# A change to a kernel

A Trainium2 kernel in raw Bass. Each change is traced through the code before it is run; then its result is given, and at the end why.

## The inputs

From the reference program:

~~~python
kernel_name = 'mk_recurrent_d1_jaxref_r8_88a42d'
~~~

The reference program's inputs, by name, type and shape:

~~~text
L0_attn_hidden_states: float32 [8, 512, 256]
L0_attn_Wq: float32 [256, 32, 64]
L0_attn_bq: float32 [32, 64]
L0_attn_Wk: float32 [256, 8, 64]
L0_attn_bk: float32 [8, 64]
L0_attn_Wv: float32 [256, 8, 64]
L0_attn_bv: float32 [8, 64]
L0_attn_Wo: float32 [32, 64, 256]
L0_attn_bo: float32 [256]
L0_attn_sinks: float32 [32]
L0_ffn_weight: float32 [256, 256]
L0_ffn_weight_scale: float32 []
L0_ffn_bias: float32 [256]
~~~

## The kernel

This version passes the check below. Parts that the changes do not touch are left out, as marked.

~~~python
from contextlib import ExitStack
import numpy as np
import concourse.bass as bass
import concourse.mybir as mybir
F32 = mybir.dt.float32
F32R = mybir.dt.float32r
BF16 = mybir.dt.bfloat16
U32 = mybir.dt.uint32
ALU = mybir.AluOpType
ACT = mybir.ActivationFunctionType
AX = mybir.AxisListType
P = 128
BATCH, SEQ, M = 8, 512, 256
HEADS, KV, D = 32, 8, 64
GROUP = HEADS // KV
TILES = SEQ // P
KT = M // P
HALF = D // 2
QUAD = P // HALF
QUADS = KV // QUAD
STEPS = BATCH * KV
NR = 2 * GROUP
DV = D + 1
V_SLOTS = KV + 1
W_K, W_V, W_Q = 0, QUADS * 2 * P, QUADS * 2 * P + KV * D
W_ALL = W_Q + KV * 2 * P
WINDOW = 128
WAVELENGTH = 150000.0
SCALE = D ** -0.25
LN_EPS = 1e-5
FP8_MAX, SCALE_EPS = 448.0, 1e-7
MASKED = -1e30
LOWEST = -3e38
EXPONENT_BITS = 0x7F800000
FP8_MIN_NORMAL = 2.0 ** -6
ROUND_TO_4_BITS = 1.5 * 2.0 ** 20
NP = 6
SIGMOID_LOWEST = -87.0
CHUNK = 1536
W_CHUNKS, O_CHUNKS = 2 * KT, 4
N_CHUNKS = W_CHUNKS + O_CHUNKS + 1
FIRST_CHUNKS = KT
Q_IN = 16 * 3 * GROUP
K_IN = 16 * 6
BLOCKS = [[k for k in (t - 1, t + 1, t) if 0 <= k < TILES] for t in range(TILES)]
FIRST = [sum(len(b) for b in BLOCKS[:t]) for t in range(TILES + 1)]
CUT = [sum(len(b) - 1 for b in BLOCKS[:t]) for t in range(TILES + 1)]
NB, NCUT = FIRST[-1], CUT[-1]
def upto(eng, sem, count):
    if count > 0:
        eng.wait_ge(sem, count)
def stand_apart(eng, passed):
    eng.sem_inc(passed, 1)
def back(step, q, n):
    return (step, q - n) if q >= n else (step - 1, q - n + TILES)
def real(step):
    return 0 <= step < STEPS
def window(q):
    k0 = max(q - 1, 0)
    return k0, (min(q + 1, TILES - 1) - k0 + 1) * P
# ... lines 61 to 74 left out
def gated_window_attention(nc, x, w_all, b_q, b_k, b_v, w_o, b_o, sinks, w_ffn, w_scale, b_ffn, rope_cos, rope_sin,
# ... lines 76 to 78 left out
    with ExitStack() as ctx:
        def sb(name, shape, dt):
            return ctx.enter_context(nc.sbuf_tensor(name, shape, dt))
# ... lines 82 to 120 left out
        q_odd = sb("q_odd", [P, SEQ], F32)
        q_first = sb("q_first", [P, SEQ], F32)
        q_second = sb("q_second", [P, SEQ], F32)
        q_first_hi = sb("q_first_hi", [P, SEQ], F32)
        q_second_hi = sb("q_second_hi", [P, SEQ], F32)
        k_first = sb("k_first", [P, SEQ], F32)
        k_second = sb("k_second", [P, SEQ], F32)
        k_first_hi = sb("k_first_hi", [P, SEQ], F32)
        k_second_hi = sb("k_second_hi", [P, SEQ], F32)
        qT_full = sb("qT_full", [P, 2, GROUP, SEQ], F32R)
        qT_high = sb("qT_high", [P, 2, GROUP, SEQ], F32R)
        kT_high = sb("kT_high", [P, 3, SEQ], F32R)
        kT_low = sb("kT_low", [P, 3, SEQ], F32R)
        v = sb("v", [P, V_SLOTS, TILES, DV], F32)
        neg_parts = sb("neg_parts", [P, 2, 2, NR], F32R)
        own_rows = sb("own_rows", [NR, GROUP], F32)
        junk = sb("junk", [P, 2, 3 * P], BF16)
        row_max = sb("row_max", [P, 2, 2, GROUP], F32)
        neg_max = sb("neg_max", [P, 2, GROUP], F32)
        sink_arg = sb("sink_arg", [P, 2, 2, GROUP], F32)
        sink_exp = sb("sink_exp", [P, 2, TILES, GROUP], F32)
        stage = sb("stage", [P, 2 * CHUNK], F32)
        prob = stage[:, 0:NP * GROUP * P].rearrange("p (s n) -> p s n", s=NP)
        den = sb("den", [P, GROUP], F32)
        rden = sb("rden", [P, GROUP], F32)
        o_norm = sb("o_norm", [P, GROUP, D], F32)
        oT_hi = sb("oT_hi", [P, 2, KT * P], F32R)
        oT_lo = sb("oT_lo", [P, 2, KT * P], F32R)
        def bank(name):
            return ctx.enter_context(nc.psum_tensor(name, [P, 512], F32))
        ring = [bank(f"ring{i}") for i in range(3)]
        score = [bank(f"score{i}") for i in range(2)]
        pv_bank = bank("pv_bank")
        acc = [bank(f"acc{i}") for i in range(2)]
        pv = pv_bank[:, 0:GROUP * DV].rearrange("p (h d) -> p h d", h=GROUP)
        def sem(name):
            return ctx.enter_context(nc.semaphore(name))
        s_const_in = sem("const_in")
        s_id_memset = sem("id_memset")
        s_id_ready = sem("id_ready")
        s_rows_self = sem("rows_self")
        s_ones_ready = sem("ones_ready")
        s_w_hi_done = sem("w_hi_done")
        s_w_lo_done = sem("w_lo_done")
        s_w_scaled = sem("w_scaled")
        s_x_got = sem("x_got")
        s_x_odd_got = sem("x_odd_got")
        s_x_even_got = sem("x_even_got")
        s_res_got = sem("res_got")
        s_out_put = sem("out_put")
        s_ln_bn = sem("ln_bn")
        s_ln_stat = sem("ln_stat")
        s_ln_eps = sem("ln_eps")
        s_ln_rstd = sem("ln_rstd")
        s_xn_done = sem("xn_done")
        s_ln_done = sem("ln_done")
# ... lines 177 to 218 left out
        s_max_turned_pe = sem("max_turned_pe")
        s_max_rows_done = sem("max_rows_done")
        s_max_pe = sem("max_pe")
        s_max_done = sem("max_done")
# ... lines 223 to 238 left out
        stage_in = [ctx.enter_context(nc.semaphore(f"stage_in{j}")) for j in range(2)]
# ... lines 240 to 251 left out
        FFN_CHUNK = W_CHUNKS
        def staged(n):
            width = chunks[n][1].shape[-1]
            return stage[:, (n % 2) * CHUNK:(n % 2) * CHUNK + width]
        def first_x(m):
            if m == 0:
                return x_in, s_x_got, 16
            return (gate, s_x_odd_got, 16 * (m // 2 + 1)) if m % 2 else (x_res, s_x_even_got, 16 * (m // 2))
        @block.sync
        def _(sp):
            def load_x(m):
                if m >= 3:
                    sp.wait_ge(s_ln_done, m - 1)
                buf, got, _ = first_x(m)
                sp.dma_start(buf[:, :, :], x_t[m]).then_inc(got, 16)
            def load_chunk(n):
                if n >= 2:
                    sp.wait_ge(s_w_lo_done, n - 1)
                sp.dma_start(staged(n), chunks[n][0]).then_inc(stage_in[n % 2], 16)
            def keys_in(t):
                quad, r = t // QUAD, slice(t % QUAD * HALF, (t % QUAD + 1) * HALF)
                sp.wait_ge(s_k_lo, 2 * quad + 2)
                upto(sp, s_score_pe, NB * (t - 2))
                upto(sp, s_kT_in, K_IN * t)
                for row, part in ((0, k_first_hi), (HALF, k_second_hi), (D, k_first_hi), (D + HALF, k_second_hi)):
                    sp.dma_start(kT_high[row:row + HALF, t % 3, :].bitcast(F32), part[r, :]).then_inc(s_kT_in, 16)
                for row, part in ((0, k_first), (HALF, k_second)):
                    sp.dma_start(kT_low[row:row + HALF, t % 3, :].bitcast(F32), part[r, :]).then_inc(s_kT_in, 16)
            def queries_in(a, row, low, high, ready, done):
                sp.wait_ge(ready, a + 1)
                upto(sp, s_score_pe, NB * (a - 1))
                upto(sp, done, Q_IN * a)
                for h in range(GROUP):
                    r = slice(h * HALF, (h + 1) * HALF)
                    sp.dma_start(qT_full[row:row + HALF, a % 2, h, :].bitcast(F32), low[r, :]).then_inc(done, 16)
                    sp.dma_start(qT_full[D + row:D + row + HALF, a % 2, h, :].bitcast(F32), high[r, :]) \
                        .then_inc(done, 16)
                    sp.dma_start(qT_high[row:row + HALF, a % 2, h, :].bitcast(F32), high[r, :]).then_inc(done, 16)
            def result(n, j):
                sp.wait_ge(s_fin_done, n * 2 + j + 1)
                sp.dma_start(out_t[n][:, 2 * j:2 * j + 2, :], x_res[:, 2 * j:2 * j + 2, :]).then_inc(s_out_put, 16)
            def step(it):
                n, k = it // KV, it % KV
                t, a = it + 2, it + 2
                if real(t) and t % QUAD:
                    keys_in(t)
                if k == 0 and n >= 1:
                    result(n - 1, 0)
                if real(t) and t % QUAD == 0:
                    keys_in(t)
                if real(a):
                    queries_in(a, 0, q_first, q_first_hi, s_first_lo, s_qT_first_in)
                    queries_in(a, HALF, q_second, q_second_hi, s_second_lo, s_qT_second_in)
                if k == 0 and n >= 1:
                    result(n - 1, 1)
                if it == 0:
                    sp.wait_ge(s_xq_done, 2)
                    sp.dma_start(x_in[:, :, :], x_t[1]).then_inc(s_x_got, 16)
                if k == 2 and 0 <= n < BATCH:
                    if n == 0:
                        sp.wait_ge(s_ln_done, BATCH)
                    else:
                        sp.wait_ge(s_out_put, 32 * n)
                    sp.dma_start(x_res[:, :, :], x_t[n]).then_inc(s_res_got, 16)
                if k == KV - 1 and 0 <= n < BATCH - 2:
                    sp.wait_ge(s_xq_done, 2 * n + 4)
                    sp.dma_start(x_in[:, :, :], x_t[n + 2]).then_inc(s_x_got, 16)
            load_x(0)
            load_chunk(0)
            load_chunk(1)
            for dst, src in consts:
                sp.dma_start(dst, src).then_inc(s_const_in, 16)
            load_x(1)
            load_x(2)
# ... lines 326 to 329 left out
                if m + 1 < N_CHUNKS:
                    load_chunk(m + 1)
                if m == 5:
                    step(-2)
            for it in range(-1, STEPS + 1):
                step(it)
            sp.wait_ge(s_out_put, 32 * BATCH)
        @block.gpsimd
        def _(pool):
            nc.gpsimd.memset(ident[:, :], 0.0).then_inc(s_id_memset, 1)
            nc.gpsimd.memset(mask[:, :], 0.0).then_inc(s_id_memset, 1)
            nc.gpsimd.memset(eps[:, :], LN_EPS).then_inc(s_id_memset, 1)
            nc.gpsimd.memset(minus_half[:, :], -0.5).then_inc(s_id_memset, 1)
            nc.gpsimd.memset(v[:, :, :, :], 1.0).then_inc(s_id_memset, 1)
            nc.gpsimd.memset(ones[:, :], 1.0).then_inc(s_ones_ready, 1)
            nc.gpsimd.memset(own_rows[:, :], 1.0).then_inc(s_id_memset, 1)
            pool.wait_ge(s_id_memset, 6)
            nc.gpsimd.affine_select(out=ident[:, :], in_=ident[:, :], compare_op=ALU.not_equal, fill=1.0, base=0,
                                    pattern=[[-1, P]], channel_multiplier=1).then_inc(s_id_ready, 1)
            nc.gpsimd.affine_select(out=own_rows[:, :], in_=own_rows[:, :], compare_op=ALU.is_ge, fill=0.0, base=0,
                                    pattern=[[-2, GROUP]], channel_multiplier=1).then_inc(s_rows_self, 1)
            pool.wait_ge(s_rows_self, 1)
            nc.gpsimd.affine_select(out=own_rows[:, :], in_=own_rows[:, :], compare_op=ALU.is_ge, fill=0.0, base=1,
                                    pattern=[[2, GROUP]], channel_multiplier=-1).then_inc(s_id_ready, 1)
            nc.gpsimd.affine_select(out=mask[:, 0:P], in_=mask[:, 0:P], compare_op=ALU.is_ge, fill=MASKED, base=0,
                                    pattern=[[1, P]], channel_multiplier=-1).then_inc(s_id_ready, 1)
            nc.gpsimd.affine_select(out=mask[:, 2 * P:], in_=mask[:, 2 * P:], compare_op=ALU.is_ge, fill=MASKED,
                                    base=0, pattern=[[-1, P]], channel_multiplier=1).then_inc(s_id_ready, 1)
            def rstd_of(i):
                pool.wait_ge(s_ln_stat, i + 1)
                nc.gpsimd.tensor_tensor(var_eps[:, :], moments[:, :, 1], eps[:, :], ALU.add).then_inc(s_ln_eps, 1)
                pool.wait_ge(s_ln_eps, i + 1)
                nc.gpsimd.tensor_tensor(rstd[:, :], var_eps[:, :], minus_half[:, :], ALU.pow).then_inc(s_ln_rstd, 1)
            def turn_even(a):
                pool.wait_ge(s_even_done, a + 1)
                upto(pool, s_qT_first_in, Q_IN * a)
                upto(pool, s_qT_second_in, Q_IN * a)
                nc.gpsimd.tensor_tensor(q_first[:, :], q_even[:, :], cos[:, :], ALU.mult).then_inc(s_rope, 1)
                nc.gpsimd.tensor_tensor(q_second[:, :], q_even[:, :], sin[:, :], ALU.mult).then_inc(s_rope, 1)
            def turn_odd(a):
                pool.wait_ge(s_odd_done, a + 1)
                nc.gpsimd.tensor_tensor(q_second_hi[:, :], q_odd[:, :], sin[:, :], ALU.mult).then_inc(s_rope, 1)
                pool.wait_ge(s_rope, 6 * a + 3)
                nc.gpsimd.tensor_tensor(q_first[:, :], q_first[:, :], q_second_hi[:, :], ALU.subtract) \
                    .then_inc(s_rope, 1)
            def turn_rest(a):
                nc.gpsimd.tensor_tensor(q_odd[:, :], q_odd[:, :], cos[:, :], ALU.mult).then_inc(s_rope, 1)
                pool.wait_ge(s_rope, 6 * a + 5)
                nc.gpsimd.tensor_tensor(q_second[:, :], q_second[:, :], q_odd[:, :], ALU.add).then_inc(s_rope, 1)
            def first_low(a):
                pool.wait_ge(s_first_hi, a + 1)
                nc.gpsimd.tensor_tensor(q_first[:, :], q_first[:, :], q_first_hi[:, :], ALU.subtract) \
                    .then_inc(s_first_lo, 1)
            def second_low(a):
                pool.wait_ge(s_second_hi, a + 1)
                nc.gpsimd.tensor_tensor(q_second[:, :], q_second[:, :], q_second_hi[:, :], ALU.subtract) \
                    .then_inc(s_second_lo, 1)
            def keys_sum(quad):
                pool.wait_ge(s_k_turned, 4 * quad + 4)
                nc.gpsimd.tensor_tensor(k_first[:, :], k_first[:, :], k_first_hi[:, :], ALU.subtract) \
                    .then_inc(s_k_summed, 1)
                nc.gpsimd.tensor_tensor(k_second[:, :], k_second[:, :], k_second_hi[:, :], ALU.add) \
                    .then_inc(s_k_summed, 1)
            def keys_low(quad):
                pool.wait_ge(s_k_hi, 2 * quad + 2)
                nc.gpsimd.tensor_tensor(k_first[:, :], k_first[:, :], k_first_hi[:, :], ALU.subtract) \
                    .then_inc(s_k_lo, 1)
                nc.gpsimd.tensor_tensor(k_second[:, :], k_second[:, :], k_second_hi[:, :], ALU.subtract) \
                    .then_inc(s_k_lo, 1)
            def finish(n, j):
                pool.wait_ge(s_gated, n * 2 + j + 1)
                pool.wait_ge(s_res_got, 16 * n + 16)
                nc.gpsimd.tensor_tensor(x_res[:, 2 * j:2 * j + 2, :], x_res[:, 2 * j:2 * j + 2, :],
                                        gate[:, 2 * j:2 * j + 2, :], ALU.add).then_inc(s_fin_done, 1)
            def cut(c, q):
                for n, k in enumerate(BLOCKS[q]):
                    if k == q:
                        continue
                    pool.wait_ge(s_exp_done, NB * c + FIRST[q] + n + 1)
                    sign = 1 if k > q else -1
                    pr = prob[:, q % 2 * 3 + n, :].rearrange("p (h n) -> p h n", h=GROUP)
                    stand_apart(pool, s_pool_passed)
                    nc.gpsimd.affine_select(out=pr, in_=pr, compare_op=ALU.is_ge, fill=0.0, base=0,
                                            pattern=[[0, GROUP], [sign, P]], channel_multiplier=-sign) \
                        .then_inc(s_cut_done, 1)
            def step(it):
# ... lines 416 to 440 left out
                    if k == 0 and n >= 1 and q in (1, 3):
                        finish(n - 1, q // 2)
            rstd_of(0)
            rstd_of(1)
            for it in range(-2, STEPS + 1):
                step(it)
        @block.scalar
        def _(act):
            def chunk_high(n):
                act.wait_ge(stage_in[n % 2], 16 * (n // 2 + 1))
                if n == FFN_CHUNK:
                    act.wait_ge(s_const_in, 16 * len(consts))
                    nc.scalar.activation(staged(n), staged(n), ACT.Copy, scale=scale_w[:, 0:1]).then_inc(s_w_scaled, 1)
                    act.wait_ge(s_w_scaled, 1)
                nc.scalar.activation(chunks[n][1], staged(n), ACT.Copy).then_inc(s_w_hi_done, 1)
            act.wait_ge(s_id_ready, 4)
            nc.scalar.activation(ident_b[:, :], ident[:, :], ACT.Copy).then_inc(s_id_ready, 1)
            nc.scalar.activation(ident_r[:, :], ident[:, :], ACT.Copy).then_inc(s_id_ready, 1)
            def x_high(m, k):
                act.wait_ge(s_xT_pe, m * KT + k + 1)
                nc.scalar.activation(xT_hi[:, k, :], ring[2 - k][:, :], ACT.Copy).then_inc(s_xT_hi_done, 1)
            def xq_turned(m, k):
                act.wait_ge(s_xqT_pe, m * KT + k + 1)
                nc.scalar.activation(xqT[:, k, :], ring[2 - k][:, :], ACT.Copy).then_inc(s_xqT_done, 1)
            def scale_x(m):
                act.wait_ge(s_inv_ready, 1)
                act.wait_ge(s_xn_done, m + BATCH if m else 1)
                act.wait_ge(s_xT_pe, m * KT + KT)
                nc.scalar.activation(x_in[:, :, :], x_in[:, :, :], ACT.Copy, scale=inv_scale[:, 0:1]) \
                    .then_inc(s_x_scaled, 1)
            def ffn_exp(n, j):
                act.wait_ge(s_ffn_clamped, n * 2 + j + 1)
                nc.scalar.activation(ffn_e[:, :, :], ffn_e[:, :, :], ACT.Exp, scale=-1.0) \
                    .then_inc(s_ffn_exp, 1)
            def exps(c, q, n):
                act.wait_ge(s_score_pe, NB * c + FIRST[q] + n + 1)
                nc.scalar.activation(prob[:, q % 2 * 3 + n, :], score[(FIRST[q] + n) % 2][:, :], ACT.Exp) \
                    .then_inc(s_exp_done, 1)
            def even_out(a):
                act.wait_ge(s_q_pe, 2 * a + 1)
                upto(act, s_rope, 6 * (a - 1) + 2)
                nc.scalar.activation(q_even[:, :], ring[1][:, :], ACT.Identity,
                                     bias=q_bias[:, a % KV * 2:a % KV * 2 + 1]).then_inc(s_even_done, 1)
            def odd_out(a):
                act.wait_ge(s_q_pe, 2 * a + 2)
                upto(act, s_rope, 6 * a)
                nc.scalar.activation(q_odd[:, :], ring[1][:, :], ACT.Identity,
                                     bias=q_bias[:, a % KV * 2 + 1:a % KV * 2 + 2]).then_inc(s_odd_done, 1)
            def first_high(a):
                act.wait_ge(s_rope, 6 * a + 4)
                nc.scalar.activation(q_first_hi[:, :].bitcast(F32R), q_first[:, :], ACT.Copy).then_inc(s_first_hi, 1)
            def second_high(a):
                act.wait_ge(s_rope, 6 * a + 6)
                nc.scalar.activation(q_second_hi[:, :].bitcast(F32R), q_second[:, :], ACT.Copy) \
                    .then_inc(s_second_hi, 1)
            def keys_high(quad):
                act.wait_ge(s_k_summed, 2 * quad + 2)
                nc.scalar.activation(k_first_hi[:, :].bitcast(F32R), k_first[:, :], ACT.Copy).then_inc(s_k_hi, 1)
                nc.scalar.activation(k_second_hi[:, :].bitcast(F32R), k_second[:, :], ACT.Copy).then_inc(s_k_hi, 1)
            def max_rows(s, pair):
                act.wait_ge(s_max_turned_pe, 2 * s + pair + 1)
                for h in range(GROUP):
                    last = nc.scalar.activation(qT_high[D:D + NR, s % 2, h, pair * 2 * P:(pair + 1) * 2 * P],
                                                ring[2][0:NR, 0:2 * P], ACT.Copy, scale=own_rows[:, h:h + 1])
                last.then_inc(s_max_rows_done, 1)
                nc.scalar.activation(sink_exp[:, s % 2, 2 * pair:2 * pair + 2, :], sink_arg[:, pair, :, :], ACT.Exp) \
                    .then_inc(s_sink_done, 1)
            def o_high(c, q):
                act.wait_ge(s_oT_pe, TILES * c + q + 1)
                nc.scalar.activation(oT_hi[:, q % 2, :], ring[2][:, 0:KT * P], ACT.Copy).then_inc(s_oT_hi_done, 1)
            def step(it):
                n, k = it // KV, it % KV
                a, b = it + 2, it + 1
                quad = 2 * n + 1 + k // 4
                for q in range(TILES):
                    fill = (it + 2) * TILES + q
                    other = chunk_at(n, k, q)
                    if it == 0 and q == 0:
                        scale_x(0)
                        act.wait_ge(s_w_lo_done, N_CHUNKS)
                    if q == 0 and real(a):
                        even_out(a)
# ... lines 523 to 545 left out
                    if q == 1 and k in (2, 6) and quad < BATCH * QUADS:
                        keys_high(quad)
                    if it < 0 and fill + FIRST_CHUNKS < N_CHUNKS:
                        chunk_high(fill + FIRST_CHUNKS)
                    if (k, q) in ((2, 0), (4, 0)) and 0 <= n < BATCH:
                        ffn_exp(n, k // 2 - 1)
# ... lines 552 to 560 left out
        def _(dve):
            def statistics(buf, tiles):
                for t in tiles:
                    nc.vector.bn_stats(stats[:, t, :], buf[:, t, :]).then_inc(s_ln_bn, 1)
            def moments_of(i):
                upto(dve, s_xn_done, i)
                for t in range(TILES):
                    dve.wait_ge(s_ln_bn, TILES * i + t + 1)
                    stand_apart(dve, s_dve_passed)
                    last = nc.vector.bn_aggr(moments[:, t, :], stats[:, t, :])
                last.then_inc(s_ln_stat, 1)
            def normalise(i, buf, tiles):
                dve.wait_ge(s_ln_rstd, i + 1)
                for t in tiles:
                    last = nc.vector.tensor_scalar(buf[:, t, :], buf[:, t, :], moments[:, t, 0:1], rstd[:, t:t + 1],
                                                   ALU.subtract, ALU.mult)
                if TILES - 1 in tiles:
                    last.then_inc(s_xn_done, 1)
            def measure(m):
                dve.wait_ge(s_xn_done, m + 1)
                buf, _, _ = first_x(m)
                nc.vector.tensor_reduce(absmax[:, m:m + 1], buf[:, :, :], AX.XY, ALU.max,
                                        apply_absolute_value=True).then_inc(s_ln_done, 1)
            def chunk_low(n):
                dve.wait_ge(s_w_hi_done, n + 1)
                _, hi, lo = chunks[n]
                nc.vector.tensor_tensor(lo, staged(n), hi.bitcast(F32), ALU.subtract).then_inc(s_w_lo_done, 1)
            def exponents(m, j):
                dve.wait_ge(s_x_scaled, m + 1)
                if j:
                    dve.wait_ge(s_xq_done, 2 * m + 1)
                val, big = x_in[:, 2 * j:2 * j + 2, :], ffn_e[:, :, :]
                nc.vector.tensor_scalar(big.bitcast(U32), val.bitcast(U32), EXPONENT_BITS, None,
                                        ALU.bitwise_and).then_inc(s_quant_self, 1)
                dve.wait_ge(s_quant_self, 6 * m + 3 * j + 1)
                nc.vector.tensor_scalar(big, big, FP8_MIN_NORMAL, ROUND_TO_4_BITS, ALU.max, ALU.mult) \
                    .then_inc(s_quant_self, 1)
            def quantise(m, j):
                val, big = x_in[:, 2 * j:2 * j + 2, :], ffn_e[:, :, :]
                dve.wait_ge(s_quant_self, 6 * m + 3 * j + 2)
                nc.vector.tensor_tensor(val, val, big, ALU.add).then_inc(s_quant_self, 1)
                dve.wait_ge(s_quant_self, 6 * m + 3 * j + 3)
                upto(dve, s_xqT_pe, KT * m)
                nc.vector.tensor_tensor(xq[:, 2 * j:2 * j + 2, :], val, big, ALU.subtract).then_inc(s_xq_done, 1)
            def x_low(m, k):
                dve.wait_ge(s_xT_hi_done, KT * m + k + 1)
                nc.vector.tensor_tensor(xT_lo[:, k, :], ring[2 - k][:, :], xT_hi[:, k, :].bitcast(F32),
                                        ALU.subtract).then_inc(s_xT_lo_done, 1)
            def ffn_bias_on(n, j):
                upto(dve, s_fin_done, (n - 1) * 2 + j + 1)
                dve.wait_ge(s_ffn_pe, n * 2 + j + 1)
                nc.vector.tensor_tensor(gate[:, 2 * j:2 * j + 2, :],
                                        ring[2][:, :].rearrange("p (t m) -> p t m", t=2),
                                        ffn_bias[:, :].rearrange("p (a m) -> p a m", a=1)
                                        .broadcast_to([P, 2, M]), ALU.add).then_inc(s_ffn_z, 1)
            def ffn_clamp(n, j):
                dve.wait_ge(s_ffn_z, n * 2 + 2)
                dve.wait_ge(s_xq_done, n * 2 + 2)
                upto(dve, s_gate_done, n * 2 + j)
                nc.vector.tensor_scalar(ffn_e[:, :, :], gate[:, 2 * j:2 * j + 2, :], SIGMOID_LOWEST, None,
                                        ALU.max).then_inc(s_ffn_clamped, 1)
            def ffn_one_more(n, j):
                dve.wait_ge(s_ffn_exp, n * 2 + j + 1)
                nc.vector.tensor_scalar(ffn_e[:, :, :], ffn_e[:, :, :], 1.0, None, ALU.add).then_inc(s_ffn_sum, 1)
            def ffn_invert(n, j, part):
                if part == 0:
                    dve.wait_ge(s_ffn_sum, n * 2 + j + 1)
                e = ffn_e[:, part // 2, part % 2 * P:(part % 2 + 1) * P]
                nc.vector.reciprocal(e, e).then_inc(s_ffn_inverse, 1)
            def ffn_gate(n, j):
                dve.wait_ge(s_ffn_inverse, n * 8 + j * 4 + 4)
                pair = gate[:, 2 * j:2 * j + 2, :]
                nc.vector.tensor_tensor(pair, pair, ffn_e[:, :, :], ALU.mult).then_inc(s_gate_done, 1)
            def gated(n, j):
                if j == 0:
                    dve.wait_ge(s_gate_done, n * 2 + 2)
                dve.wait_ge(s_wo_pe, (n + 1) * TILES * KV - TILES + 2 + 2 * j)
                pair = gate[:, 2 * j:2 * j + 2, :]
                sums = ffn_e[:, :, :]
                nc.vector.tensor_tensor(sums, acc[j][:, :].rearrange("p (t m) -> p t m", t=2),
                                        out_bias[:, :].rearrange("p (a m) -> p a m", a=1).broadcast_to([P, 2, M]),
                                        ALU.add).then_inc(s_fin_read, 1)
                dve.wait_ge(s_fin_read, n * 2 + j + 1)
                nc.vector.tensor_tensor(pair, sums, pair, ALU.mult).then_inc(s_gated, 1)
            def keys_turn(quad, odd):
                dve.wait_ge(s_k_pe, 2 * quad + odd + 1)
                b = k_bias[:, quad % QUADS * 2 + odd:quad % QUADS * 2 + odd + 1]
                if odd:
                    parts = ((k_first_hi, sin), (k_second_hi, cos))
                else:
                    upto(dve, s_kT_in, K_IN * QUAD * quad)
                    parts = ((k_first, cos), (k_second, sin))
                for dst, turn in parts:
                    nc.vector.scalar_tensor_tensor(dst[:, :], ring[1][:, :], b, turn[:, :], ALU.add, ALU.mult) \
                        .then_inc(s_k_turned, 1)
            def values(m, t):
                dve.wait_ge(s_v_pe, TILES * m + t + 1)
                last = KV - 1 + m % 2
                nc.vector.tensor_tensor(v[:, 0:KV - 1, t, 0:D],
                                        ring[1][:, 0:(KV - 1) * D].rearrange("p (g d) -> p g d", d=D),
                                        v_bias[:, 0:(KV - 1) * D].rearrange("p (g d) -> p g d", d=D), ALU.add)
                nc.vector.tensor_tensor(v[:, last, t, 0:D], ring[1][:, (KV - 1) * D:], v_bias[:, (KV - 1) * D:],
                                        ALU.add).then_inc(s_v_done, 1)
            def maximum(b, q, h):
                dve.wait_ge(s_max_pe, TILES * GROUP * b + GROUP * q + h + 1)
                if q % 2 == 0 and h == 0:
                    upto(dve, s_neg_done, 2 * b + q // 2 - 2 + 1)
                k0, cols = window(q)
                m0 = (k0 - q + 1) * P
                stand_apart(dve, s_dve_passed)
                nc.vector.tensor_tensor_reduce(junk[:, h % 2, 0:cols], ring[h % 2][:, 0:cols], mask[:, m0:m0 + cols],
                                               1.0, LOWEST, ALU.add, ALU.max,
                                               row_max[:, q // 2, q % 2, h:h + 1]).then_inc(s_max_done, 1)
            def negated(s, pair):
                g, i = s % KV, 2 * s + pair
                dve.wait_ge(s_max_done, TILES * GROUP * s + 2 * GROUP * (pair + 1))
                upto(dve, s_sink_done, i - 1)
                n_s = neg_sink[:, g * GROUP:(g + 1) * GROUP].rearrange("p (a h) -> p a h", a=1) \
# ... lines 679 to 701 left out
            def o_low(c, q):
                dve.wait_ge(s_oT_hi_done, TILES * c + q + 1)
                nc.vector.tensor_tensor(oT_lo[:, q % 2, :], ring[2][:, 0:KT * P], oT_hi[:, q % 2, :].bitcast(F32),
                                        ALU.subtract).then_inc(s_oT_lo_done, 1)
            def largest():
                dve.wait_ge(s_ln_done, BATCH)
                nc.vector.tensor_reduce(amax[:, :], absmax[:, :], AX.X, ALU.max).then_inc(s_amax_done, 1)
                dve.wait_ge(s_amax_pe, 1)
                nc.vector.tensor_reduce(scale_row[:, 0:1], ring[2][0:1, 0:P], AX.X, ALU.max).then_inc(s_amax_self, 1)
                dve.wait_ge(s_amax_self, 1)
                nc.vector.tensor_scalar(scale_row[:, 1:2], scale_row[:, 0:1], 1.0 / FP8_MAX, SCALE_EPS, ALU.mult,
                                        ALU.max).then_inc(s_amax_self, 1)
                dve.wait_ge(s_amax_self, 2)
                nc.vector.reciprocal(scale_row[:, 2:3], scale_row[:, 1:2]).then_inc(s_amax_self, 1)
                dve.wait_ge(s_scale_pe, 1)
                nc.vector.tensor_copy(inv_scale[:, :], ring[2][:, 0:1]).then_inc(s_inv_ready, 1)
            def beside(it, n, k, q):
                m = n + 1
                fill = (it + 2) * TILES + q
                if it < 0:
# ... lines 722 to 726 left out
                    if 3 <= fill + 2 <= BATCH:
                        measure(fill + 1)
                    if fill == BATCH - 1:
                        largest()
                    return
# ... lines 732 to 761 left out
            def step(it):
                n, k = it // KV, it % KV
                b = it + 1
                for q in range(TILES):
                    fill = (it + 2) * TILES + q
                    other = chunk_at(n, k, q)
                    if q == 0 and real(it):
# ... lines 769 to 777 left out
                        elif other[0] == "x":
                            x_low(other[1], 0)
                            x_low(other[1], 1)
                    for h in range(GROUP):
                        if h == GROUP - 1 and real(back(it, q, 2)[0]):
                            o_low(*back(it, q, 2))
                        if real(b):
                            maximum(b, q, h)
                    if real(back(it, q, 1)[0]):
                        normalised(*back(it, q, 1))
                    if it < 0 and fill + 2 < BATCH:
                        normalise(fill + 2, first_x(fill + 2)[0], range(TILES))
                    if it < 0 and fill + FIRST_CHUNKS < N_CHUNKS:
                        chunk_low(fill + FIRST_CHUNKS)
            nc.vector.memset(kT_low[D:D + 32, :, :].bitcast(F32), 1.0).then_inc(s_ones_ready, 1)
            dve.wait_ge(s_x_got, 16)
            statistics(x_in, range(TILES))
            moments_of(0)
            normalise(0, x_in, range(TILES))
            measure(0)
            chunk_low(0)
            x_low(0, 0)
            x_low(0, 1)
            chunk_low(1)
            dve.wait_ge(s_const_in, 16 * len(consts))
            nc.vector.tensor_scalar(neg_sink[:, :], neg_sink[:, :], -1.0, None, ALU.mult).then_inc(s_sink_negated, 1)
            dve.wait_ge(s_x_odd_got, 16)
            statistics(gate, range(TILES))
            moments_of(1)
            keys_turn(0, 0)
            keys_turn(0, 1)
# ... lines 809 to 814 left out
        def _(pe):
            def turn_x(m, k):
                for t in range(TILES):
                    last = nc.tensor.transpose(ring[2 - k][:, t * P:(t + 1) * P], x_in[:, t, k * P:(k + 1) * P],
                                               ident[:, :])
                last.then_inc(s_xT_pe, 1)
            def turn_xq(m, k):
                for t in range(TILES):
                    last = nc.tensor.matmul(ring[2 - k][:, t * P:(t + 1) * P], xq[:, t, k * P:(k + 1) * P],
                                            ident_b[:, :], start=True, stop=True)
                last.then_inc(s_xqT_pe, 1)
            def ffn(n, j):
                pe.wait_ge(s_xqT_done, n * KT + KT)
                for t in range(2):
                    tile = 2 * j + t
                    for k in range(KT):
                        for part in (ffn_hi, ffn_lo):
                            last = nc.tensor.matmul(ring[2][:, t * M:(t + 1) * M], xqT[:, k, tile * P:(tile + 1) * P],
                                                    part[:, k * M:(k + 1) * M], start=(k == 0 and part is ffn_hi),
                                                    stop=(k == KT - 1 and part is ffn_lo))
                last.then_inc(s_ffn_pe, 1)
            def project(col, done):
                products = [(w, xs, k) for k in range(KT)
                            for w, xs in ((w_hi, xT_hi), (w_lo, xT_hi), (w_hi, xT_lo))]
                for n, (w, xs, k) in enumerate(products):
                    last = nc.tensor.matmul(ring[1][:, :], w[:, k, col:col + P], xs[:, k, :], start=(n == 0),
                                            stop=(n == len(products) - 1))
                last.then_inc(done, 1)
            def project_values(t):
                products = [(xs, w, k) for k in range(KT)
                            for xs, w in ((xT_hi, w_hi), (xT_hi, w_lo), (xT_lo, w_hi))]
                for n, (xs, w, k) in enumerate(products):
                    last = nc.tensor.matmul(ring[1][:, :], xs[:, k, t * P:(t + 1) * P], w[:, k, W_V:W_V + KV * D],
                                            start=(n == 0), stop=(n == len(products) - 1))
                last.then_inc(s_v_pe, 1)
            def queries(a, odd):
                if odd:
                    pe.wait_ge(s_even_done, a + 1)
                else:
                    upto(pe, s_max_done, TILES * GROUP * (a - 1) if a > 1 else 0)
                    if a == KV * 0:
                        pe.wait_ge(s_k_turned, 4)
                    if a == 1:
                        pe.wait_ge(s_odd_done, 1)
                    if a == 2:
                        pe.wait_ge(s_w_lo_done, N_CHUNKS)
                project(W_Q + (a % KV * 2 + odd) * P, s_q_pe)
            def turn_max(s, pair):
                pe.wait_ge(s_neg_done, 2 * s + pair + 1)
                upto(pe, s_max_rows_done, 2 * s + pair)
                for t in range(2):
                    last = nc.tensor.matmul(ring[2][0:NR, t * P:(t + 1) * P], neg_parts[:, pair, t, :], ident_r[:, :],
                                            start=True, stop=True)
                last.then_inc(s_max_turned_pe, 1)
            def score_rows(b, q, h, it):
                if q == 0 and h == 0:
# ... lines 871 to 873 left out
                if h == 1:
# ... lines 875 to 877 left out
                    elif other is not None:
                        ring1_read(other)
                upto(pe, s_max_done, TILES * GROUP * b + GROUP * q + h - 1)
                k0, cols = window(q)
                nc.tensor.matmul(ring[h % 2][:, 0:cols], qT_full[:, b % 2, h, q * P:(q + 1) * P],
                                 kT_high[:, b % 3, k0 * P:k0 * P + cols], start=True, stop=True).then_inc(s_max_pe, 1)
            def ring1_read(other):
                kind, i, j = other
                if kind == "k":
                    pe.wait_ge(s_k_turned, 4 * i + 2 * j + 2)
                elif kind == "v":
                    pe.wait_ge(s_v_done, TILES * i + j + 1)
                elif kind == "x":
                    pe.wait_ge(s_xT_lo_done, KT * i + KT)
                else:
                    pe.wait_ge(s_xqT_done, KT * i + KT)
            def scores(c, q, n):
                k, blk = BLOCKS[q][n], FIRST[q] + n
                if n == 0 and q % 2 == 0:
                    pe.wait_ge(s_max_rows_done, 2 * c + q // 2 + 1)
                upto(pe, s_exp_done, NB * c + blk - 1)
                nc.tensor.matmul(score[blk % 2][:, :], kT_high[:, c % 3, k * P:(k + 1) * P],
                                 qT_full[:, c % 2, :, q * P:(q + 1) * P], start=True, stop=False)
                nc.tensor.matmul(score[blk % 2][:, :], kT_low[0:D + NR, c % 3, k * P:(k + 1) * P],
                                 qT_high[0:D + NR, c % 2, :, q * P:(q + 1) * P], start=False, stop=True) \
                    .then_inc(s_score_pe, 1)
            def weigh(c, q, h):
                if h == 0:
                    if c % KV == 0:
                        pe.wait_ge(s_v_done, TILES * (c // KV) + min(q + 2, TILES))
                    pe.wait_ge(s_exp_done, NB * c + FIRST[q + 1])
                    pe.wait_ge(s_cut_done, NCUT * c + CUT[q + 1])
                    upto(pe, s_norm_done, TILES * c + q)
                slot = c % KV if c % KV < KV - 1 else KV - 1 + c // KV % 2
                for n, k in enumerate(BLOCKS[q]):
                    last = nc.tensor.matmul(pv[:, h, :], prob[:, q % 2 * 3 + n, h * P:(h + 1) * P],
                                            v[:, slot, k, :], start=(n == 0), stop=(n == len(BLOCKS[q]) - 1))
                if h == GROUP - 1:
                    last.then_inc(s_pv_pe, 1)
            def turn_o(c, q):
                pe.wait_ge(s_norm_done, TILES * c + q + 1)
                upto(pe, s_oT_lo_done, TILES * c + q)
                o_flat = o_norm[:, :, :].rearrange("p h d -> p (h d)")
                for k in range(KT):
                    last = nc.tensor.transpose(ring[2][:, k * P:(k + 1) * P], o_flat[:, k * P:(k + 1) * P],
                                               ident[:, :])
                last.then_inc(s_oT_pe, 1)
            def out_project(c, q):
                fresh = c % KV == 0 and q % 2 == 0
                if fresh:
                    upto(pe, s_fin_read, (c // KV - 1) * 2 + q // 2 + 1)
                pe.wait_ge(s_oT_lo_done, TILES * c + q + 1)
                for k in range(KT):
                    for left, right in ((oT_hi, wo_hi), (oT_hi, wo_lo), (oT_lo, wo_hi)):
                        col = (c % KV * KT + k) * M
                        last = nc.tensor.matmul(acc[q // 2][:, (q % 2) * M:(q % 2 + 1) * M],
                                                left[:, q % 2, k * P:(k + 1) * P], right[:, col:col + M],
                                                start=fresh and k == 0 and left is oT_hi and right is wo_hi, stop=True,
                                                skip_group_check=True)
                last.then_inc(s_wo_pe, 1)
            def largest():
                pe.wait_ge(s_amax_done, 1)
                pe.wait_ge(s_max_rows_done, 1)
                nc.tensor.transpose(ring[2][0:1, 0:P], amax[:, :], ident[:, :]).then_inc(s_amax_pe, 1)
                pe.wait_ge(s_amax_self, 3)
                nc.tensor.matmul(ring[2][:, 0:1], ones[:, :], scale_row[:, 2:3], start=True, stop=True) \
                    .then_inc(s_scale_pe, 1)
            def other_chunk(other, b, q):
                kind, i, j = other
                upto(pe, s_max_done, TILES * GROUP * b + GROUP * q)
                if kind == "k":
                    project(W_K + (i % QUADS * 2 + j) * P, s_k_pe)
# ... lines 950 to 957 left out
            def step(it):
                n, k = it // KV, it % KV
                b = it + 1
                for q in range(TILES):
                    other = chunk_at(n, k, q)
                    c1, c2, c3 = back(it, q, 1), back(it, q, 2), back(it, q, 3)
                    def ring2_free():
                        if real(c3[0]):
                            pe.wait_ge(s_oT_lo_done, TILES * c3[0] + c3[1] + 1)
                    def row(h):
                        if real(b):
                            score_rows(b, q, h, it)
                    def weighed(h):
                        if real(c1[0]):
                            weigh(*c1, h)
                    def maxima_turn():
                        if q == 0 and real(it):
                            ring2_free()
                            if it == 0:
                                pe.wait_ge(s_inv_ready, 1)
                            turn_max(it, 1)
                        if q == 2 and real(b):
                            ring2_free()
                            turn_max(b, 0)
                    def heads_turn():
                        if real(c2[0]):
                            if q == 0 and real(it):
                                pe.wait_ge(s_max_rows_done, 2 * it + 2)
                            if q == 2 and real(b):
                                pe.wait_ge(s_max_rows_done, 2 * b + 1)
                            if other is not None and other[0] == "x":
                                pe.wait_ge(s_xT_lo_done, KT * other[1] + 1)
# ... lines 990 to 1015 left out
                        scores(it, q, 2)
                    row(0)
                    weighed(0)
                    maxima_turn()
                    if it == -1 and q == 3:
                        largest()
                    row(1)
                    weighed(1)
                    weighed(2)
                    row(2)
                    heads_turn()
                    weighed(3)
                    row(3)
                    if real(c3[0]):
                        out_project(*c3)
            pe.wait_ge(s_id_ready, 6)
            pe.wait_ge(s_ones_ready, 2)
            pe.wait_ge(s_xn_done, 1)
            turn_x(0, 0)
            turn_x(0, 1)
            pe.wait_ge(s_xT_lo_done, KT)
            pe.wait_ge(s_w_lo_done, FIRST_CHUNKS)
            project(W_K, s_k_pe)
            pe.wait_ge(s_k_turned, 2)
            project(W_K + P, s_k_pe)
            for it in range(-2, STEPS + 1):
                step(it)
def kernel(L0_attn_hidden_states, L0_attn_Wq, L0_attn_bq, L0_attn_Wk, L0_attn_bk, L0_attn_Wv, L0_attn_bv, L0_attn_Wo,
           L0_attn_bo, L0_attn_sinks, L0_ffn_weight, L0_ffn_weight_scale, L0_ffn_bias):
    import concourse.bacc as bacc
    from concourse.bass_utils import run_bass_kernel_spmd
    def host(a):
        return np.asarray(a)
    wq = host(L0_attn_Wq).reshape(KT, P, KV, GROUP, HALF, 2).transpose(0, 1, 2, 5, 3, 4).reshape(KT, P, KV * 2 * P)
    wk = host(L0_attn_Wk).reshape(KT, P, QUADS, QUAD, HALF, 2).transpose(0, 1, 2, 5, 3, 4) \
        .reshape(KT, P, QUADS * 2 * P)
    wv = host(L0_attn_Wv).reshape(KT, P, KV * D)
    w_all = np.concatenate([wk, wv, wq], axis=2)
    b_q = host(L0_attn_bq).reshape(KV, GROUP, HALF, 2).transpose(1, 2, 0, 3).reshape(P, KV * 2)
    b_k = host(L0_attn_bk).reshape(QUADS, QUAD, HALF, 2).transpose(1, 2, 0, 3).reshape(P, QUADS * 2)
    w_o = host(L0_attn_Wo).reshape(KV * KT, P, M).transpose(1, 0, 2).reshape(P, KV * KT * M)
    w_ffn = host(L0_ffn_weight).T.reshape(KT, P, M).transpose(1, 0, 2).reshape(P, KT * M)
    inv_freq = np.float32(1.0) / np.float32(WAVELENGTH) ** (np.arange(D // 2, dtype=np.float32) * np.float32(2.0) / D)
    freqs = np.arange(SEQ, dtype=np.float32)[:, None] * inv_freq.astype(np.float32)[None, :]
    cos = np.tile((np.cos(freqs) * np.float32(SCALE)).T, (QUAD, 1))
    sin = np.tile((np.sin(freqs) * np.float32(SCALE)).T, (QUAD, 1))
# ... lines 1062 to 1067 left out
    args = [nc.dram_tensor(n, a.shape, mybir.dt.from_np(a.dtype), kind="ExternalInput").ap()
            for n, a in arrays.items()]
    out = nc.dram_tensor("out", (BATCH, SEQ, M), F32, kind="ExternalOutput").ap()
# ... lines 1071 to 1074 left out
~~~

## The check

Each version is built for the chip and then run in the instruction-level simulator with its race detector on. The run must end, and the outputs must be finite and agree with the reference within bounds. A version can fail by a data race, a semaphore race, a deadlock, NaN or inf, wrong values, a read of memory that it has not written, or a refusal by the build. The simulator fills memory that was never written with NaN and refuses most reads of bytes that still belong to an earlier tile.

## Change 1, to the kernel above

~~~diff
--- before.py
+++ after.py
@@ -133,7 +133,7 @@
         kT_low = sb("kT_low", [P, 3, SEQ], F32R)
         v = sb("v", [P, V_SLOTS, TILES, DV], F32)
         neg_parts = sb("neg_parts", [P, 2, 2, NR], F32R)
-        own_rows = sb("own_rows", [NR, GROUP], F32)
+        turned_rows = sb("turned_rows", [NR, 2 * P], F32)
         junk = sb("junk", [P, 2, 3 * P], BF16)
         row_max = sb("row_max", [P, 2, 2, GROUP], F32)
         neg_max = sb("neg_max", [P, 2, GROUP], F32)
@@ -158,7 +158,7 @@
         s_const_in = sem("const_in")
         s_id_memset = sem("id_memset")
         s_id_ready = sem("id_ready")
-        s_rows_self = sem("rows_self")
+        s_rows_in = sem("rows_in")
         s_ones_ready = sem("ones_ready")
         s_w_hi_done = sem("w_hi_done")
         s_w_lo_done = sem("w_lo_done")
@@ -287,6 +287,13 @@
                     sp.dma_start(qT_full[D + row:D + row + HALF, a % 2, h, :].bitcast(F32), high[r, :]) \
                         .then_inc(done, 16)
                     sp.dma_start(qT_high[row:row + HALF, a % 2, h, :].bitcast(F32), high[r, :]).then_inc(done, 16)
+            def rows_in(s, pair):
+                sp.wait_ge(s_max_rows_done, 2 * s + pair + 1)
+                if s == 0 and pair == 0:
+                    sp.wait_ge(s_ones_ready, 3)
+                for h in range(GROUP):
+                    sp.dma_start(qT_high[D + 2 * h:D + 2 * h + 2, s % 2, h, pair * 2 * P:(pair + 1) * 2 * P]
+                                 .bitcast(F32), turned_rows[2 * h:2 * h + 2, :]).then_inc(s_rows_in, 16)
             def result(n, j):
                 sp.wait_ge(s_fin_done, n * 2 + j + 1)
                 sp.dma_start(out_t[n][:, 2 * j:2 * j + 2, :], x_res[:, 2 * j:2 * j + 2, :]).then_inc(s_out_put, 16)
@@ -295,8 +302,12 @@
                 t, a = it + 2, it + 2
                 if real(t) and t % QUAD:
                     keys_in(t)
+                if real(it):
+                    rows_in(it, 1)
                 if k == 0 and n >= 1:
                     result(n - 1, 0)
+                if real(it + 1):
+                    rows_in(it + 1, 0)
                 if real(t) and t % QUAD == 0:
                     keys_in(t)
                 if real(a):
@@ -342,15 +353,9 @@
             nc.gpsimd.memset(minus_half[:, :], -0.5).then_inc(s_id_memset, 1)
             nc.gpsimd.memset(v[:, :, :, :], 1.0).then_inc(s_id_memset, 1)
             nc.gpsimd.memset(ones[:, :], 1.0).then_inc(s_ones_ready, 1)
-            nc.gpsimd.memset(own_rows[:, :], 1.0).then_inc(s_id_memset, 1)
-            pool.wait_ge(s_id_memset, 6)
+            pool.wait_ge(s_id_memset, 5)
             nc.gpsimd.affine_select(out=ident[:, :], in_=ident[:, :], compare_op=ALU.not_equal, fill=1.0, base=0,
                                     pattern=[[-1, P]], channel_multiplier=1).then_inc(s_id_ready, 1)
-            nc.gpsimd.affine_select(out=own_rows[:, :], in_=own_rows[:, :], compare_op=ALU.is_ge, fill=0.0, base=0,
-                                    pattern=[[-2, GROUP]], channel_multiplier=1).then_inc(s_rows_self, 1)
-            pool.wait_ge(s_rows_self, 1)
-            nc.gpsimd.affine_select(out=own_rows[:, :], in_=own_rows[:, :], compare_op=ALU.is_ge, fill=0.0, base=1,
-                                    pattern=[[2, GROUP]], channel_multiplier=-1).then_inc(s_id_ready, 1)
             nc.gpsimd.affine_select(out=mask[:, 0:P], in_=mask[:, 0:P], compare_op=ALU.is_ge, fill=MASKED, base=0,
                                     pattern=[[1, P]], channel_multiplier=-1).then_inc(s_id_ready, 1)
             nc.gpsimd.affine_select(out=mask[:, 2 * P:], in_=mask[:, 2 * P:], compare_op=ALU.is_ge, fill=MASKED,
@@ -453,7 +458,7 @@
                     nc.scalar.activation(staged(n), staged(n), ACT.Copy, scale=scale_w[:, 0:1]).then_inc(s_w_scaled, 1)
                     act.wait_ge(s_w_scaled, 1)
                 nc.scalar.activation(chunks[n][1], staged(n), ACT.Copy).then_inc(s_w_hi_done, 1)
-            act.wait_ge(s_id_ready, 4)
+            act.wait_ge(s_id_ready, 3)
             nc.scalar.activation(ident_b[:, :], ident[:, :], ACT.Copy).then_inc(s_id_ready, 1)
             nc.scalar.activation(ident_r[:, :], ident[:, :], ACT.Copy).then_inc(s_id_ready, 1)
             def x_high(m, k):
@@ -499,10 +504,9 @@
                 nc.scalar.activation(k_second_hi[:, :].bitcast(F32R), k_second[:, :], ACT.Copy).then_inc(s_k_hi, 1)
             def max_rows(s, pair):
                 act.wait_ge(s_max_turned_pe, 2 * s + pair + 1)
-                for h in range(GROUP):
-                    last = nc.scalar.activation(qT_high[D:D + NR, s % 2, h, pair * 2 * P:(pair + 1) * 2 * P],
-                                                ring[2][0:NR, 0:2 * P], ACT.Copy, scale=own_rows[:, h:h + 1])
-                last.then_inc(s_max_rows_done, 1)
+                upto(act, s_rows_in, 16 * GROUP * (2 * s + pair))
+                nc.scalar.activation(turned_rows[:, :].bitcast(F32R), ring[2][0:NR, 0:2 * P], ACT.Copy) \
+                    .then_inc(s_max_rows_done, 1)
                 nc.scalar.activation(sink_exp[:, s % 2, 2 * pair:2 * pair + 2, :], sink_arg[:, pair, :, :], ACT.Exp) \
                     .then_inc(s_sink_done, 1)
             def o_high(c, q):
@@ -790,6 +794,7 @@
                     if it < 0 and fill + FIRST_CHUNKS < N_CHUNKS:
                         chunk_low(fill + FIRST_CHUNKS)
             nc.vector.memset(kT_low[D:D + 32, :, :].bitcast(F32), 1.0).then_inc(s_ones_ready, 1)
+            nc.vector.memset(qT_high[D:D + HALF, :, :, :].bitcast(F32), 0.0).then_inc(s_ones_ready, 1)
             dve.wait_ge(s_x_got, 16)
             statistics(x_in, range(TILES))
             moments_of(0)
@@ -894,7 +899,7 @@
             def scores(c, q, n):
                 k, blk = BLOCKS[q][n], FIRST[q] + n
                 if n == 0 and q % 2 == 0:
-                    pe.wait_ge(s_max_rows_done, 2 * c + q // 2 + 1)
+                    pe.wait_ge(s_rows_in, 16 * GROUP * (2 * c + q // 2 + 1))
                 upto(pe, s_exp_done, NB * c + blk - 1)
                 nc.tensor.matmul(score[blk % 2][:, :], kT_high[:, c % 3, k * P:(k + 1) * P],
                                  qT_full[:, c % 2, :, q * P:(q + 1) * P], start=True, stop=False)
@@ -1028,8 +1033,8 @@
                     row(3)
                     if real(c3[0]):
                         out_project(*c3)
-            pe.wait_ge(s_id_ready, 6)
-            pe.wait_ge(s_ones_ready, 2)
+            pe.wait_ge(s_id_ready, 5)
+            pe.wait_ge(s_ones_ready, 3)
             pe.wait_ge(s_xn_done, 1)
             turn_x(0, 0)
             turn_x(0, 1)
~~~

### Trace

1. The hunks in order.
 - `own_rows` [8, 4] becomes `turned_rows` [8, 256] F32.
 - `s_rows_self` becomes `s_rows_in`.
 - New SP helper `rows_in(s, pair)`: four DMAs from `turned_rows` into `qT_high`.
 - SP `step` calls `rows_in(it, 1)` and `rows_in(it + 1, 0)`.
 - Pool drops the `own_rows` memset and two selects; its wait goes from 6 to 5.
 - ACT's first `s_id_ready` wait goes from 4 to 3.
 - `max_rows` becomes one copy into `turned_rows`, behind a wait on `s_rows_in`.
 - DVE gains a memset of `qT_high[64:96]`, incrementing `s_ones_ready`.
 - PE `scores` waits on `s_rows_in`.
 - PE start-up waits become `s_id_ready` 5 and `s_ones_ready` 3.

2. Start-up counts. The memsets left on `s_id_memset` are ident, mask, eps, minus_half and v: 5, matching the wait. `s_id_ready` gets ident and two mask selects, 3, then two ACT copies, 5. Each wait needs every increment it names. `s_ones_ready` gets one from Pool (`ones`) and two from DVE: 3 in total, and both new waits ask for 3. Any further reader of `s_id_ready` would be in unprinted lines.

3. Same values? The old mask kept row p of head h where p - 2h >= 0 and 1 + 2h - p >= 0, so p is 2h or 2h+1, and multiplied the rest by zero. The new DMA copies source rows 2h:2h+2 to partitions 64+2h:64+2h+2 of head h. For h=3 this is source 6:8 and partitions 70:72, inside D+NR=72. Columns `pair * 256:(pair + 1) * 256` are 256 wide, as `turned_rows` is. Unowned rows must be zero: the memset covers partitions 64..95 of both slots, all four heads and all columns. `queries_in` writes `qT_high` only at rows 0:32 and 32:64, so the zeros stay. The values agree.

4. Legality. ACT reads `ring[2][0:8, 0:256]` in PSUM and writes SBUF through a 4-byte bitcast. The DMA goes SBUF to SBUF with F32 on both sides, so it needs no cast and SP may issue it. The memset starts at partition 64 and uses the same bitcast form as the one on `kT_low`. The matmul operands keep type F32R. The Trainium skill's page on DMA requires the partition to come from dim 0, which holds for two partitions with a contiguous 1 KiB run each.

5. Can the memset collide with the first `rows_in`? `if s == 0 and pair == 0: sp.wait_ge(s_ones_ready, 3)` precedes the first of these DMAs, and later ones follow it on SP. PE's start-up wait for 3 covers reads of the zero rows. The memset and `queries_in` touch disjoint partitions.

6. `turned_rows` has one buffer. Index i = 2s + pair. ACT waits `s_rows_in >= 64 * i` before overwriting; each group adds 4*16 = 64. For i=0 there is no wait and nothing to protect. For i=1 it waits 64, so all four DMAs of i=0 have landed. For i=127 (s=63, pair=1) it waits 8128, exactly the earlier 127 groups.

7. Could mixed completions satisfy a count early? As the Trainium skill's DMA page warns, only full counts say that data landed when DMAs share a semaphore. Group i+1 is issued only after `s_max_rows_done >= i + 2`, which ACT posts only after its wait for 64*(i+1). So no two groups are in flight together. PE's count, 64*(2c+1) at q=0 or 64*(2c+2) at q=2, is a group boundary. No partial mixture reaches it.

8. Is overwriting slot s%2 ordered after the scores of s-2? `turn_max(s, 0)` is in PE step s-1 at q=2, while the printed `scores(it, q, 2)` belongs to step it, so c=s-2 was handled a step earlier. The matmul carrying `s_max_turned_pe` follows them on PE, and the tensor-engine page states that matmuls complete in program order. ACT waits on that, and SP waits on ACT. The previous DMA into this slot is covered by step 6.

9. `ring[2]` release. `s_max_rows_done` now fires on the single reader, so `turn_max` and `heads_turn` still wait for the end of the PSUM read. PE's move from `s_max_rows_done` to `s_rows_in` is stronger: every DMA follows the former. The wait numbers for q=0 and q=2 match pairs 0 and 1.

10. Does SP's serial queue make a cycle? First trip: SP step -2 has neither call. SP step -1 does `keys_in(1)`, then `rows_in(0, 0)`, which needs `turn_max(0, 0)` in PE step -1 at q=2. That uses maxima of b=0, fed by `keys_in(0)` and `queries_in(0)` from SP step -2. `queries_in(1)` behind it is used by PE step 0. No cycle there.

11. Middle trip, it=10 (n=1, k=2). t=12 is a multiple of 4, so no keys come first. `rows_in(10, 1)` needs PE step 10 q=0. `rows_in(11, 0)` needs PE step 10 q=2, with b=11 queries loaded in SP step 9. ACT's `max_rows(11, 0)` needs `rows_in(10, 1)`, which is ahead on SP. `keys_in(12)` and `queries_in(12)` follow; the latter already waits for NB*11, all scores of c=10, which is later than q=2's turn. The new blocking adds no earlier dependence.

12. Trip with a result, it=8. `keys_in(10)` waits NB*8 scores, finished in step 7. `rows_in(8, 1)` comes before `result(0, 0)`, so scores at q=2 do not depend on the result. `result(0, 0)` needs `finish(0, 0)` at Pool q=1, after `gated`, whose `s_wo_pe` count is met by `out_project(7, 1)` at the end of PE q=0 (back by 3). `rows_in(9, 0)` after it is first needed in step 9 for scores and for ACT's pair 1. Closed on the printed waits.

13. The x reload at k=7 waits `s_xq_done >= 2n + 4` before the next `rows_in(it, 1)`. The position of that quantisation is in left-out lines of `beside`; at n=0 it is m=1. If it ran late in the next step, the reload could now hold up score rows. The printed lines do not show this, so it remains a residual doubt.

14. Last trips. SP it=63: `rows_in(63, 1)` runs and `real(64)` is false. At it=64 neither runs. Groups total 128, and PE's last wait is 64*128 = 8192. Space grows about 1 KiB per partition; the total cannot be formed from the printed lines.

15. Weighing. Values, counts, buffer reuse and operands hold. The riskiest new access is the DMA read of the single `turned_rows` against ACT's next write, closed by `upto(act, s_rows_in, 16 * GROUP * (2 * s + pair))`. The remaining risk is a hang through SP order in unprinted lines. The forecast is a pass.

Verdict before the run: it passes the check (chance of passing: 82 in 100).

### Result

The version passed the check. It also gave the right result on a Trainium2 chip.

## Why change 1 passed

A near version failed with a data race:

~~~text
RaceCondition: Serialization hazard (Pool instruction with Q7 core 4 writing SBUF partitions 64-79 then Pool instruction with Q7 core 0 writing SBUF partitions 64-79): the earlier instruction is Pool instruction #9 and engine Pool is only synchronized with Pool instructions through #4 when the current instruction issues; two Q7 cores both reading, or both writing, the same 16 SBUF partitions at the same time can corrupt data and hang the Pool engine (seen on trn2 hardware). Make the Pool engine wait for the earlier instruction's completion before it issues the current one.
Earlier instruction:
[cut]
~~~

From that version to this one:

~~~diff
--- before.py
+++ after.py
@@ -354,5 +354,4 @@
             nc.gpsimd.memset(v[:, :, :, :], 1.0).then_inc(s_id_memset, 1)
             nc.gpsimd.memset(ones[:, :], 1.0).then_inc(s_ones_ready, 1)
-            nc.gpsimd.memset(qT_high[D:D + HALF, :, :, :].bitcast(F32), 0.0).then_inc(s_ones_ready, 1)
             pool.wait_ge(s_id_memset, 5)
             nc.gpsimd.affine_select(out=ident[:, :], in_=ident[:, :], compare_op=ALU.not_equal, fill=1.0, base=0,
@@ -796,4 +795,5 @@
                         chunk_low(fill + FIRST_CHUNKS)
             nc.vector.memset(kT_low[D:D + 32, :, :].bitcast(F32), 1.0).then_inc(s_ones_ready, 1)
+            nc.vector.memset(qT_high[D:D + HALF, :, :, :].bitcast(F32), 0.0).then_inc(s_ones_ready, 1)
             dve.wait_ge(s_x_got, 16)
             statistics(x_in, range(TILES))
~~~

The added zero fill of `qT_high` is the delicate place, because it starts at partition 64. Here it is `nc.vector.memset(qT_high[D:D + HALF, :, :, :].bitcast(F32), 0.0)`, so no Q7 core runs it.

In the near version the same fill stood on Pool after the `v` and `ones` memsets and before `pool.wait_ge(s_id_memset, 5)`. The settled rule counts Q7 cores from the operand's start partition, so core 0 serves 64-79 of that fill. In an operand that starts at 0, core 4 serves them. The message reports exactly this: core 4 writing 64-79, then core 0, with Pool synchronized only through #4 while the earlier instruction is #9. The part of it printed here names no tensors. The earlier one is likely the `v` memset, as `ones` appears to have a single partition from its use with `scale_row`.

The Trainium skill's GPSIMD page says consecutive Pool instructions are no barrier between cores. The write-write hazard and its possible hang come from the message.

On Vector, the fill is ordered before the first `rows_in` and before PE by their waits for `s_ones_ready` 3. Reuse of `turned_rows` is held by `upto(act, s_rows_in, 16 * GROUP * (2 * s + pair))`.

The trace in hindsight. The forecast was right. Recounted: `s_id_memset` 5, `s_id_ready` 5, `s_ones_ready` 3, last ACT wait 64*127 = 8128, last PE wait 64*128 = 8192.

Steps 5 to 7 decide it: fill before the first DMA, one `turned_rows` group in flight, waits at group boundaries. Steps 4 and 5 checked the fill's legality and order but did not say that its engine matters, which is what the near version's run exposes.

Step 13 left open a hang through the `x_in` reload in SP order, and step 14 a space total. Both rested on left-out lines; the pass settles both for this version. Steps 8 and 12 also leaned on partly printed step order.

To carry over. If the instruction is on Vector, check its semaphore order with readers and later writers instead.
